# A change to a kernel

A Trainium2 kernel in Tile. Each change is traced through the code before it is run; then its result is given, and at the end why.

## The inputs

The reference program's inputs, by name, type and shape:

~~~text
x: float32 [8, 512, 32, 32]
L0_conv_Wq: float32 [512, 512]
L0_conv_bq: float32 [512]
L0_conv_Wk: float32 [512, 512]
L0_conv_bk: float32 [512]
L0_conv_Wv: float32 [512, 512]
L0_conv_bv: float32 [512]
L0_conv_Wp: float32 [512, 512]
L0_conv_bp: float32 [512]
L1_conv_g_w: float32 [256, 512]
L1_conv_g_b: float32 [256]
L1_conv_theta_w: float32 [256, 512]
L1_conv_theta_b: float32 [256]
L1_conv_phi_w: float32 [256, 512]
L1_conv_phi_b: float32 [256]
L1_conv_W_w: float32 [512, 256]
L1_conv_W_b: float32 [512]
L1_conv_gamma: float32 [512]
L1_conv_beta: float32 [512]
~~~

## The kernel

This version passes the check below. Parts that the changes do not touch are left out, as marked.

~~~python
from contextlib import ExitStack
import concourse.bass as bass
import concourse.tile as tile
from concourse import mybir
from concourse.masks import make_identity
from concourse._compat import with_exitstack
F32 = mybir.dt.float32
I32 = mybir.dt.int32
AF = mybir.ActivationFunctionType
ALU = mybir.AluOpType
AX = mybir.AxisListType
PSUM = bass.MemoryType.PSUM
# ... lines 13 to 17 left out
def attention_nonlocal_kernel(tc: tile.TileContext, a: dict, out: bass.AP):
# ... lines 19 to 22 left out
def unshifted(ctx: ExitStack, tc: tile.TileContext, a: dict, out: bass.AP):
    nc = tc.nc
    B, C, H, W = a["x"].shape
    N = H * W
    CC = C // P
    NB = N // P
# ... lines 29 to 32 left out
    CI = a["WgT"].shape[1]
# ... lines 34 to 39 left out
    xp = ctx.enter_context(tc.tile_pool(name="xp", bufs=2))
    mats = ctx.enter_context(tc.tile_pool(name="mats", bufs=1))
    wr = ctx.enter_context(tc.tile_pool(name="wr", bufs=4))
    wf0 = ctx.enter_context(tc.tile_pool(name="wf0", bufs=2))
    w3 = ctx.enter_context(tc.tile_pool(name="w3", bufs=3))
    foldp = ctx.enter_context(tc.tile_pool(name="foldp", bufs=1))
    ring = ctx.enter_context(tc.tile_pool(name="ring", bufs=12))
    psum = ctx.enter_context(tc.tile_pool(name="psum", bufs=1, space=PSUM))
    dram = ctx.enter_context(tc.tile_pool(name="dram", bufs=1, space=DRAM))
    x_v = a["x"].rearrange("b (cc p) h w -> b p cc (h w)", p=P)
    out_v = out.rearrange("b (cc p) h w -> b p cc (h w)", p=P)
    def pe(ins):
        tc.keep_in_program_order(ins)
    dve = sp = pe
    free = ["s0", "s1", "s2", "s3"]
    def bank(tag, name):
        return psum.tile([P, 2, 512], F32, tag=tag, name=name)
    def next_bank(name):
        free.append(free.pop(0))
        return bank(free[-1], name)
# ... lines 60 to 70 left out
    turned = {n: a[n].rearrange("(c p) f -> p c f", p=P) for n in ("WqT", "WvT", "WkT", "WpT", "WgT")}
    theta, phi = (a[n].rearrange("(c p) f -> p c f", p=P) for n in ("WthetaT", "WphiT"))
    kept, corner = {}, {}
    def quarter(name, m, k):
        ks = slice(k * CC // 2, (k + 1) * CC // 2)
        if name == "tp":
            return (theta, phi)[m][:, ks, :]
        half = turned[name].shape[2] // 2
        return turned[name][:, ks, m * half:(m + 1) * half]
    def weight_sums(w, a21, which=(3, 4, 5, 6), pin=lambda ins: None, engine=None):
        for to, l, r, op in ((3, a21, w[2], ALU.add), (4, w[3], w[0], ALU.subtract),
                             (5, w[0], a21, ALU.subtract), (6, w[1], w[4], ALU.subtract)):
            if to in which:
                pin((engine or nc.vector).tensor_tensor(w[to], l, r, op))
    plan = []
    for b in range(1, B):
        plan += ["WqT", "WvT", "WkT", "WpT", "tp"] + (["WgT"] if b < B - 1 else [])
    plan += ["WgT", "WpT", "tp", "WgT"]
    loaded, ahead = [], {"unit": [], "first": []}
    PAIRS = ((1, 6), (3, 4), (5, 2))
    UNITS = {"WqT": PAIRS, "WkT": PAIRS, "WvT": PAIRS, "WpT": ((1, 2), (3, 4, 5), (6,)), "tp": ((1, 2), (3, 4, 5), (6,)),
             "WgT": (range(7),)}
    WIDTH = 14 * P
    class Weights:
        def __init__(self, name):
            self.name, self.half, self.at, self.extra, self.tiles = name, quarter(name, 0, 0).shape[2], {}, {}, {}
            self.shape = (P, 7, 2, self.half)
        def __getitem__(self, at):
            if not isinstance(at, tuple):
                return self.at[at]
            return self.at[at[1]][(slice(None), *at[2:])]
        def blocks(self, n):
            return (0,) if n == "first" else UNITS[self.name][n]
        def roomy(self, n):
            return len(self.blocks(n)) == 2 or self.name == "WpT" and self.blocks(n) == (6,)
        def place(self, n, t):
            size, to = 2 * self.half, 0
            blocks = self.blocks(n)
            for i in blocks:
                self.at[i] = t[:, to:to + size].rearrange("p (k f) -> p k f", k=2)
                to += size
                if self.roomy(n):
                    self.extra[i] = t[:, to:to + 3 * P].rearrange("p (i f) -> p i f", i=3)
                    to += 3 * P
            self.tiles[n] = t[:, :to]
            return blocks
        def whole(self, n):
            t = self.tiles[n]
            if not self.roomy(n):
                return t
            return t.rearrange("p (b f) -> p b f", b=len(self.blocks(n)))[:, :, :2 * self.half]
        def inner(self, i):
            a, extra = self.at[i], self.extra[i]
            return [a[:, 0, :P], a[:, 1, :P], a[:, 1, P:], a[:, 0, P:], extra[:, 0], extra[:, 1], extra[:, 2]]
    def fetch(w, n, t=None, dma=None):
        dma, name = dma or nc.sync, w.name
        if t is None:
            t = wf0.tile([P, 2 * w.half], F32, tag="w0", name=f"w0_{name}") if n == "first" else \
                wr.tile([P, WIDTH], F32, tag="w", name=f"w_{name}_{n}")
        blocks = w.place(n, t)
        if name in kept:
            of = kept["plain" if w.last else name][n]
            sp(dma.dma_start(w.whole(n) if w.last else w.tiles[n], of))
            return
        if n == 0:
            corner[name] = block(f"a21_{name}")[:, :, :w.half]
            sp(dma.dma_start(corner[name], quarter(name, 1, 0)))
        for i, m, k in ((0, 0, 0), (1, 0, 1), (2, 1, 1)):
            if i in blocks:
                sp(dma.dma_start(w[i], quarter(name, m, k)))
    def objects():
        for n, name in enumerate(plan):
            w = Weights(name)
            w.last = name == "WpT" and n == len(plan) - 3
            loaded.append(w)
            ahead["unit"] += [(w, i) for i in range(len(UNITS[name]))]
            if 0 not in UNITS[name][0]:
                ahead["first"].append((w, "first"))
    def load_w(what="unit", times=1):
        for _ in range(times):
            if ahead[what]:
                fetch(*ahead[what].pop(0))
    def weights(name, sums_done=False, pin=lambda ins: None):
        w = loaded.pop(0)
        assert w.name == name
        if name not in kept and name != "tp":
            if not sums_done:
                weight_sums(w, corner[name], pin=pin)
            keep("plain" if name == "WpT" else name, w)
        return w
    def keep(name, w, which=None):
        kept.setdefault(name, {})
        for n in w.tiles if which is None else which:
            t = w.whole(n) if name == "plain" else w.tiles[n]
            kept[name][n] = dram.tile(list(t.shape), F32, tag=f"kept_{name}_{n}", name=f"kept_{name}_{n}")
            nc.sync.dma_start(kept[name][n], t)
    def inner_weights(w, i):
        a11, a12, a22, a21, s2, s3, s4 = w.inner(i)
# ... lines 169 to 171 left out
    def nest(w, i):
        for one in inner_weights(w, i):
            one()
    def keep_inner(w):
        keep(w.name, w, ("first",))
        for n, blocks in enumerate(UNITS[w.name]):
            for i in blocks:
                for one in inner_weights(w, i):
                    one()
            keep(w.name, w, (n,))
    def join_bias(t):
        t = t.rearrange("p (a n) -> p a n", a=2)
        def get(c, to):
            return lambda: nc.sync.dma_start(t[:, to, :], turned["WpT"][:, c, :])
        def more(c):
            return lambda: nc.vector.scalar_tensor_tensor(t[:, 0], t[:, 1], bv[:, c:c + 1], t[:, 0], ALU.mult, ALU.add)
        return {9: get(0, 0), 10: get(1, 1), 14: lambda: nc.vector.tensor_scalar(t[:, 0], t[:, 0], bv[:, 0:1], 1.0,
                                                                               ALU.mult, ALU.mult),
                15: more(1), 17: get(2, 1), 22: more(2), 25: get(3, 1), 30: more(3)}
# ... lines 191 to 197 left out
    def data_sums(quarters, name, which=(1, 2, 3, 4), **how):
        data = dict(zip(("11", "12", "21", "22"), quarters), name=name)
        more_sums(data, which, **how)
        return data
    def more_sums(data, which, pin=lambda ins: None, engine=None):
        for i in which:
            l, r = {1: ("12", "11"), 2: ("22", "t1"), 3: ("22", "12"), 4: ("21", "t2")}[i]
            if f"t{i}" not in data:
                data[f"t{i}"] = block(f"t{i}_{data['name']}")
            pin((engine or nc.vector).tensor_tensor(data[f"t{i}"], data[l], data[r], ALU.subtract))
    def inner_sums(data, which, pin=lambda ins: None, engine=None):
        for one in inner_parts(data, which, pin, engine):
            one()
    def inner_parts(data, which, pin=lambda ins: None, engine=None):
        d, name = data[which], f"{which}_{data['name']}"
        b11, b12, b21, b22 = (d[:, k, h * 256:(h + 1) * 256] for k in range(2) for h in range(2))
        t = block(f"i_{name}").rearrange("p a (b n) -> p (a b) n", b=2)
        data[f"inner {which}"] = {"11": b11, "21": b21, "22": b22, **{f"t{i + 1}": t[:, i] for i in range(4)}}
        return [lambda i=i, l=l, r=r: pin((engine or nc.vector).tensor_tensor(t[:, i], l, r, ALU.subtract))
                for i, (l, r) in enumerate(((b12, b11), (b22, t[:, 0]), (b22, b12), (b21, t[:, 1])))]
    def quarters_of(t):
        return [t[:, k * CC // 2:(k + 1) * CC // 2, h * 512:(h + 1) * 512] for k in range(2) for h in range(NH)]
    SEVEN = (("11", 0, "11", 0, (("11", True),)), ("s1t1", 3, "t1", 1, (("22", True),)),
             ("s2t2", 4, "t2", 0, (("12", True),)), ("s4", 6, "22", 1, (("12", False),)),
             ("s3t3", 5, "t3", 0, (("22", False),)), ("12", 1, "21", 2, (("11", False),)),
             ("t4", 2, "t4", 0, (("21", True),)))
    EARLY = (SEVEN[0], SEVEN[5], *SEVEN[1:4], ("s3t3", 5, "t3", 0, (("22", False), ("21", True))),
# ... lines 225 to 234 stand in the diff
        for n, (outer, of, q, begins) in enumerate(goes_to):
            a, d = w.inner(outer), data[f"inner {of}"]
            pair = slots[::-1] if n % 2 else slots
            begun = set()
            for _, wi, di, s, reads in SEVEN:
                ps = pair[s % 2 if s < 2 else 1][:, s // 2, n % 2 * 256:(n % 2 + 1) * 256]
                start = s not in begun
                begun.add(s)
                if positions_out:
                    ps = ps.rearrange("p (i f) -> p i f", f=P)
                    for i in range(2):
                        pe(nc.tensor.matmul(ps[:, i, :], d[di][:, i * P:(i + 1) * P], a[wi], start=start and not i,
                                            stop=True, skip_group_check=True))
                else:
                    pe(nc.tensor.matmul(ps, a[wi], d[di], start=start, stop=True, skip_group_check=True))
                for to, is_first in reads:
                    i, j = int(to[0]) - 1, int(to[1]) - 1
                    if positions_out:
                        to = q, i, j
                    else:
                        c, at = rows(q).start + i, cols(q).start + j * 256
                        to = slice(c, c + 1), slice(at, at + 256)
                    (first if is_first and begins else add)(to, ps)
                yield
    def seven(name, w, data, positions_out, first, add, between=None, early=False,
              by_chunk=False, inner=None):
        nk, half = w.shape[2], w.shape[3]
        tags = list(free)
        free[:] = [tags[3], tags[1], tags[0], tags[2]] if early else [tags[3], tags[1], tags[2], tags[0]]
        slots, begun = {}, set()
        steps, counts = iter(()), iter(())
        if inner:
            free[:] = [tags[1], tags[2], tags[3], tags[0]]
            products, goes_to, counts = INNER[inner]
            counts = iter(counts)
# ... lines 270 to 281 stand in the diff
                parts = [(ps.rearrange("p h (i f) -> p (h i) f", f=half)[:, i, :], i * half // 512,
                          lambda k, i=i: d[:, k, i * P:(i + 1) * P], lambda k: w[:, wi, k, :])
                         for i in range(512 // P)]
            else:
                parts = [(ps[:, m, :], m, lambda k, m=m: w[:, wi, k, m * P:(m + 1) * P], lambda k: d[:, k, :])
                         for m in range(half // P)]
            work = [(*part, k) for part in parts for k in range(nk)]
            if by_chunk and what in ("11", "s1t1"):
                work.sort(key=lambda one: one[4])
            for i, (to_ps, at, lhsT, rhs, k) in enumerate(work):
                pe(nc.tensor.matmul(to_ps, lhsT(k), rhs(k), start=(s, at) not in begun, stop=(k == nk - 1),
                                    skip_group_check=True))
# ... lines 294 to 300 stand in the diff
    ORDER = "0a 0b 1a 2a 2b 1b 5a 4a 5b 4b 3a 3b 6a 6b".split()
    def six(name, w, data, positions_out, at, begin, third, fills, by_scalar=False):
        fills = dict(fills)
        shape = [P, 4, 256] if positions_out else [P, 2, 512]
        temps = {}
        def to(q):
            if q[0] != "T":
                return at(q)
            if q not in temps:
                temps[q] = w3.tile(shape, F32, tag="acc", name=f"{q}_{name}")
            return temps[q]
        def piece(q, i, j):
            if positions_out:
                return to(q)[:, j * 2:j * 2 + 2, i * P:(i + 1) * P]
            return to(q)[:, i, j * 256:(j + 1) * 256]
        def add(q, of, engine=None):
            dve((engine or nc.gpsimd).tensor_tensor(to(q), to(q), to(of), ALU.add))
        def plain():
            d = data["11"]
            for half in range(2):
                ps = next_bank(f"{name}_0_{half}")[:, 0, :]
                if positions_out:
                    ps = ps.rearrange("p (i f) -> p i f", f=256)
                for i in range(2 if positions_out else 1):
                    for k in range(2):
                        if positions_out:
                            at = (half * 2 + i) * P
                            pe(nc.tensor.matmul(ps[:, i, :], d[:, k, at:at + P], w[:, 0, k, :],
                                                start=(k == 0 and i == 0), stop=(k == 1), skip_group_check=True))
                        else:
                            pe(nc.tensor.matmul(ps, w[:, 0, k, half * P:(half + 1) * P], d[:, k, :],
                                                start=(k == 0), stop=(k == 1), skip_group_check=True))
                for q in ("T6", "11"):
                    at_ = to(q)[:, half * 2:half * 2 + 2, :] if positions_out else to(q)[:, half, :]
                    begin(at_, ps, half)
            load_w("first")
        plain()
        for one in fills.pop("plain", ()):
            one()
        for n, pair in enumerate(SIX):
            if n == 2:
                add("12", "22")
                add("12", "T6")
                for one in fills.pop("middle", ()):
                    one()
            slots = [next_bank(f"{name}_in_{n}_{i}") for i in range(4)]
            free[:] = [free[2], free[3], free[0], free[1]]
            begun = set()
            for step, which in enumerate(ORDER):
                _, wi, di, chain, reads = SEVEN[int(which[0])]
                m = "ab".index(which[1])
                outer, of, q = pair[m]
                a, d = w.inner(outer)[wi], data[f"inner {of}"][di]
                ps = slots[m if not chain else 2 + m][:, chain // 2, :256]
# ... lines 355 to 363 left out
                for (i, j), is_first in reads:
                    i, j = int(i) - 1, int(j) - 1
                    if is_first and q == "T7":
                        third(piece(q, i, j), ps, piece("T6", i, j), i)
                    elif is_first and q not in ("11", "T6"):
# ... lines 369 to 371 left out
                for one in fills.pop((n, step), ()):
                    one()
            load_w()
# ... lines 375 to 383 left out
    def add_to(t, pin=lambda ins: None):
        def add(q, ps):
            at = t[:, rows(q), cols(q)]
            pin(nc.vector.tensor_tensor(at, at, ps if len(ps.shape) == 3 else ps.unsqueeze(1), ALU.add))
        return add
    xt = xp.tile([P, CC, N], F32, tag="x", name="x_0")
# ... lines 390 to 392 left out
    w_first.place("first", wf0.tile([P, C], F32, tag="w0", name="w0_WqT"))
    for n in range(3):
        w_first.place(n, wr.tile([P, WIDTH], F32, tag="w", name=f"w_WqT_{n}"))
    corner["WqT"] = block("a21_WqT")[:, :, :C // 2]
    for x_part, w_part in (((0, 1, 0), (w_first[0], 0, 0, 0, 1)), ((1, 2, 0), (w_first[0], 0, 0, 1, 2)),
# ... lines 398 to 400 left out
        at = slice(h * 512, (h + 1) * 512)
        nc.sync.dma_start(xt[:, c0:c1, at], x_v[0, :, c0:c1, at])
# ... lines 403 to 405 left out
    ps = next_bank("warm_ps")[:, 0, :]
# ... lines 407 to 409 left out
    early = mats.tile([P, 4096], F32, tag="o", name="w_early"), foldp.tile([P, 4096], F32, tag="fold", name="w_early2")
    for n, t in (("first", early[1][:, WIDTH:]), (0, early[0][:, :WIDTH]), (1, early[0][:, WIDTH:2 * WIDTH]),
                 (2, early[1][:, :WIDTH])):
        fetch(wk, n, t)
    fetch(wv, "first")
# ... lines 415 to 419 left out
    stats = const.tile([P, CC, B * NH, 6], F32, tag="stats", name="stats")
# ... lines 421 to 427 left out
        for at in (i * 4, P // 4 + 16 + i * 4):
# ... lines 429 to 431 left out
    spill = [dram.tile([P, CC, N], F32, tag=f"spill{b}", name=f"spill{b}") for b in range(B - LATE + 1)]
    spill_g = {b: dram.tile([P, IC, N + C], F32, tag=f"spillg{b}", name=f"spillg{b}")
               for b in range(B - LATE, B - 1)}
    def halves(t):
        return t.rearrange("p (h n) -> p h n", h=NH)
    def heads_of(b, what, w, bias, data, pin=lambda ins: None, steps=None, fills=None, **how):
        t = mats.tile([P, CC, N], F32, tag=what, name=f"{what}_{b}")
        if fills is not None:
            def begin(to, ps, i):
                nc.scalar.activation(to, ps, AF.Identity, bias=bias[:, i:i + 1])
            def third(to, ps, of, i):
                if what == "q":
                    nc.scalar.activation(to, ps, AF.Identity, bias=steps[:, i:i + 1])
                else:
                    dve(nc.vector.scalar_tensor_tensor(to, ps, steps[:, i:i + 1], of, ALU.add, ALU.add))
            six(f"p{what}_{b}", w, data, False, lambda q: t[:, rows(q), cols(q)], begin, third, fills,
                what == "q")
            return t
        def first(q, ps):
            for m in range(2):
                c = rows(q).start + m
                if how.get("early") and q == "21":
# ... lines 454 to 456 left out
        seven(f"p{what}_{b}", w, data, False, first, add_to(t, pin), **how)
        return t
    def values(b, w, data, fills=None):
# ... lines 460 to 464 left out
        if fills is not None:
            six(f"pv_{b}", w, data, True, at,
                lambda to, ps, _: nc.scalar.copy(to, ps),
                lambda to, ps, of, _: dve(nc.vector.tensor_tensor(to, of, ps, ALU.add)), fills)
            return v
        seven(f"pv_{b}", w, data, True, lambda q, ps: nc.scalar.copy(at(q), as_v(ps)),
              lambda q, ps: dve(nc.vector.tensor_tensor(at(q), at(q), as_v(ps), ALU.add)))
        return v
    def attention(b, q, k, v, near_end, make_f=None):
# ... lines 474 to 481 left out
        def scores(i):
            u, m = steps[i]
            p, h = units[u]
            ps = bank(tags[(0, 1, 3)[i] if i < 3 else (i + 1) % 2], f"ps_{b}_{u}_{m}")
# ... lines 486 to 491 left out
            e = block(f"e_{b}_{u}_{m}")
            nc.scalar.activation(e, ps, AF.Exp, scale=SCALE)
            es[u, m] = e
            if m == 1:
                accs[u] = w3.tile([P, 2, 512], F32, tag="acc", name=f"acc_{b}_{u}")
                nc.vector.tensor_tensor(accs[u], es[u, 0], e, ALU.add)
            elif m > 1:
                ins = nc.vector.tensor_tensor(accs[u], accs[u], e, ALU.add)
                if i == len(steps) - 1 and not make_f:
                    dve(ins)
# ... lines 502 to 505 left out
        def weighted(i):
            u, m = steps[i]
            p, _ = units[u]
            if m == 0:
                sums[u] = bank(tags[2 + u % 2], f"po_{b}_{u}")
            ps, e = sums[u], es.pop((u, m))
# ... lines 512 to 516 left out
            if m == NB - 1:
# ... lines 518 to 520 left out
                ins = nc.vector.tensor_tensor(part(u), part(u), ps[:, 1, :], ALU.add)
                if i == len(steps) - 1 and not make_f:
                    dve(ins)
# ... lines 524 to 527 left out
        def spread(u, pin=lambda ins: None, meanwhile=lambda: None):
            g, i = divmod(u, 4)
            acc = accs.pop(u).rearrange("p j n -> p (j n)")
# ... lines 531 to 543 left out
        def in_tiles(ps, sums):
            of = P // 4
            for n, (lhsT, t) in enumerate(sums):
                for i in range(4):
                    pe(nc.tensor.matmul(ps[i * of:(i + 1) * of, :], lhsT, t[:, i * 256:(i + 1) * 256],
                                        start=(n == 0), stop=(n == len(sums) - 1), skip_group_check=True))
        def all_denominators(ps):
            t = folded.pop("t")
# ... lines 552 to 559 left out
            own.append((slice(b * 64, (b + 1) * 64), d.rearrange("x (y n) -> (x y) n", y=4)))
            return d.rearrange("(j k x) m -> j k (x m)", j=2, k=2)
        def denominators(g, ps):
# ... lines 563 to 568 left out
            d = dram.tile([16, 256], F32, tag=f"last{g}", name=f"den_d_{b}_{g}")
            (nc.scalar if g else nc.sync).dma_start(d, ri.rearrange("(x s) n -> x s n", s=8)[:, 0, :])
            own.append((slice(b * 64 + g * 32, b * 64 + (g + 1) * 32), d.rearrange("x (y n) -> (x y) n", y=8)))
# ... lines 572 to 574 left out
                rows["all"] = foldp.tile([P, 8, 512], F32, tag="fold", name=f"r_{b}")
# ... lines 576 to 578 left out
        def normalize(d):
            def product(at, of, engine=None):
                dve((engine or nc.vector).tensor_tensor(at, at, of, ALU.mult))
# ... lines 582 to 598 left out
        for i in range(len(steps) + LAG):
            if make_f and i == 2:
                make_f(bank(tags[2], f"pf_{b - 1}"))
            if i < len(steps):
                scores(i)
            if not make_f or i in (len(steps) - 5, len(steps) - 3):
                near_end(i)
            if i >= LAG:
                weighted(i - LAG)
            if b == 0 and i == 8:
                aside = join_bias(folded["t"][:, 3, :])
            if b == 0 and i > 8 and i in aside:
                aside[i]()
            if b == 0 and 10 <= i < 34:
                aside_weights[i - 10]()
            if b == 0 and i == 34:
                keep("WvT", wv)
                load_w("first")
                load_w(times=3)
            if make_f and i == 46:
                first_den = denominators(0, bank(tags[2], f"den_{b}_0")[:, 0, :])
        free[:] = tags
        if make_f:
            return o["o"], lambda ps: denominators(1, ps), lambda d: normalize((first_den, d))
        return o["o"], all_denominators, normalize
    def project(b, xt, w, between, data, x1):
        def first(q, ps):
            if isinstance(q[0], slice):
                ps = ps.unsqueeze(1)
            for m in range(ps.shape[1]):
                c = rows(q).start + m
                at = xt[:, c, cols(q)]
                ins = nc.vector.scalar_tensor_tensor(at, ps[:, m, :], bp[:, c:c + 1], at, ALU.add, ALU.add)
                if b == B - 1 and q in ("11", "22"):
                    dve(ins)
        nest = 0 < b < B - 1
        plain_add = add_to(xt, dve if nest else lambda ins: None)
        def add(q, ps):
            if nest and q == "22":
                more_sums(x1, (1,), dve)
            plain_add(q, ps)
            if nest and q == "22":
                more_sums(x1, (2,), dve)
        seven(f"pp_{b}", w, data, False, first, add, between, early=b == B - 1 and "later", inner="p" if nest else None)
    tps = []
    def load_tpb(b):
        t = w3.tile([P, N], F32, tag="acc", name=f"tpb_{b}")[:, :2 * CI].rearrange("p (k i f) -> p k i f", k=2, i=1)
        for k, n in enumerate(("theta_b", "phi_b")):
            sp(nc.sync.dma_start(t[:, k, 0, :], a[n].partition_broadcast(P)))
        return t
    def theta_phi(b, w, data, tpb, between):
        tp = mats.tile([P, NB, 2 * CI], F32, tag="o", name=f"tp_{b}")
        tps[:] = [tp]
        def at(q):
            if isinstance(q, tuple):
                q, i, j = q
                m, c = (int(q[1]) - 1) * NB // 2 + j * NB // 4, (int(q[0]) - 1) * CI + i * P
                return tp[:, m:m + NB // 4, c:c + P]
            return tp[:, (int(q[1]) - 1) * NB // 2:int(q[1]) * NB // 2, (int(q[0]) - 1) * CI:int(q[0]) * CI]
        def as_tp(q, ps):
            return ps if isinstance(q, tuple) else ps.rearrange("p h (i f) -> p (h i) f", f=CI)
        def first(q, ps):
            to, of = at(q), tpb[:, int((q[0] if isinstance(q, tuple) else q)[0]) - 1]
            if isinstance(q, tuple):
                of = of[:, :, q[1] * P:(q[1] + 1) * P]
            ins = nc.vector.tensor_tensor(to, as_tp(q, ps), of.to_broadcast(list(to.shape)), ALU.add)
            if q == "11" or b:
                dve(ins)
        def add(q, ps):
            ins = nc.vector.tensor_tensor(at(q), at(q), as_tp(q, ps), ALU.add)
            if b:
                dve(ins)
        def sums():
            if "t3" not in data:
                for i in (4,) if b else (3, 4):
                    more_sums(data, (i,), dve, nc.gpsimd if b else None)
            if b:
                for of in ("t4", "21"):
                    inner_sums(data, of, dve, nc.gpsimd)
        def third_sum():
            if "t3" not in data:
                more_sums(data, (3,), dve)
        seven(f"ptp_{b}", w, data, True, first, add, {0: sums, **({1: third_sum} if b else {}), **between}, inner="tp" if b else None)
        return tp
    def f_sums(b, tp, k0):
        name = f"{'phi' if k0 else 'theta'}_{b}"
        both = block(f"s0_{name}"), block(f"s1_{name}")
        t = [both[i // 2][:, i % 2, :].rearrange("p (i f) -> p i f", f=P) for i in range(4)]
        c1, c2 = ([tp[:, h * NB // 2:(h + 1) * NB // 2, k0 + c * P:k0 + (c + 1) * P] for h in range(2)]
# ... lines 688 to 696 left out
        for to, l, r, op in ops:
# ... lines 698 to 701 left out
        at = [ps[:, i // 4, i % 4 * P:(i % 4 + 1) * P] for i in range(7)]
        for to, l, r in zip(at, ("11", "s2", "12", "s3", "s1", "22", "s4"), ("11", "s2", "21", "s3", "s1", "s4", "22")):
# ... lines 704 to 709 left out
        for to, l, r, op in ((u, f11, at[1], ALU.add), (f11, f11, at[2], ALU.add), (f22, u, at[3], ALU.add),
                             (f12, u, at[4], ALU.add), (f21, f22, at[5], ALU.add), (f22, f22, at[4], ALU.add),
                             (f12, f12, at[6], ALU.add)):
            dve(nc.vector.tensor_tensor(to, l, r, op))
        return f
    def make_f(b, tp, ps):
        f = block("f").rearrange("p a n -> p (a n)")[:, :IC * CI].rearrange("p (c d) -> p c d", c=IC)
        ps = ps[:, 0, :].rearrange("p (c d) -> p c d", c=IC)
        for c in range(IC):
            for i in range(NB):
                pe(nc.tensor.matmul(ps[:, c, :], tp[:, i, c * P:(c + 1) * P], tp[:, i, CI:],
# ... lines 721 to 723 left out
    def nonlocal_(b, xt, data, f, wg, before_wf, between=None, theta=None, tp=None):
        scaled = theta is None
        if theta:
            phi = f_sums(b, tp, CI)
# ... lines 728 to 730 left out
        g = [w3.tile([P, N], F32, tag="acc", name=f"g_{b}_{d}") for d in range(IC)]
# ... lines 732 to 736 left out
        def first(q, ps):
            d = int(q[0]) - 1
            if between and q == "21":
# ... lines 740 to 742 left out
        seven(f"pg_{b}", wg, data, False, first,
              lambda q, ps: nc.vector.tensor_tensor(part(q), part(q), ps[:, 0, :], ALU.add),
              between or {4 if theta else 5: f_meanwhile}, early=bool(between))
# ... lines 746 to 748 left out
        for d in range(IC):
            ps = next_bank(f"pwf_{b}_{d}")[:, 0, :]
# ... lines 751 to 753 left out
        if b >= B - LATE:
            late[b] = xt, g, [wf[:, d, :] for d in range(IC)]
            return
        half = C // 2
        ws = block(f"ws_{b}")
        w = [wf[:, 0, :half], wf[:, 1, :half], wf[:, 1, half:]] + [ws[:, i, j * half:(j + 1) * half]
# ... lines 760 to 763 left out
        for to, l, r in ((t[0], b12, b11), (t[1], b22, t[0]), (t[2], b22, b12), (t[3], b21, t[1])):
            nc.vector.tensor_tensor(to, l, r, ALU.subtract)
        for to, l, r, op in ((3, wf[:, 0, half:], w[2], ALU.add), (4, w[3], w[0], ALU.subtract),
                             (5, w[0], wf[:, 0, half:], ALU.subtract)):
            nc.vector.tensor_tensor(w[to], l, r, op)
        class Blocks:
            shape = (P, 7, 1, half)
            def __getitem__(self, at):
                _, i, k, m = at
                return w[i][:, m]
        def first_z(q, ps):
            for m in range(2):
                c = rows(q).start + m
                at = xt[:, c, cols(q)]
                ins = nc.vector.scalar_tensor_tensor(at, ps[:, m, :], wb[:, c:c + 1], at, ALU.add, ALU.add)
                if q == "11":
                    dve(ins)
        data = {"11": b11, "21": b21, "22": b22, "t1": t[0], "t2": t[1], "t3": t[2], "t4": t[3]}
        data = {n: d.rearrange("p (k n) -> p k n", k=1) for n, d in data.items()}
        seven(f"pz_{b}", Blocks(), data, False, first_z, add_to(xt),
              {0: lambda: dve(nc.vector.tensor_tensor(w[6], w[1], w[4], ALU.subtract))})
        for oc in range(CC):
            for h in range(NH):
                nc.vector.bn_stats(stats[:, oc, b * NH + h, :], xt[:, oc, h * 512:(h + 1) * 512])
            nc.sync.dma_start(spill[b][:, oc, :], xt[:, oc, :])
    late, z, own = {}, {}, []
    def put_away(b):
        xt, g, wf = late[b]
        spill_dma = sp if b == B - 2 else lambda ins: None
# ... lines 793 to 795 left out
    def take_back(b):
        ts = [wr.tile([P, WIDTH], F32, tag="w", name=f"gwf_{b}_{d}")[:, :N + C] for d in range(IC)]
# ... lines 798 to 805 left out
    def reload_chunks(b):
        z[b] = []
        for cc in range(CC):
            t = block(f"z_{b}_{cc}").rearrange("p h n -> p (h n)")
            nc.sync.dma_start(t, spill[b][:, cc, :])
            z[b].append(t)
    def late_unit(b, oc, h0=0, h1=NH, sums_now=True):
        _, g, wf = late[b]
        t = z[b][oc]
        ps = next_bank(f"pz_{b}_{oc}_{h0}")[:, :h1 - h0, :]
# ... lines 816 to 828 left out
    def last_z():
        order = [B - LATE, B - 1, *range(B - LATE + 1, B - 1)]
        for oc in range(CC):
            images = order if oc else [B - 1]
# ... lines 833 to 836 left out
    def begin(oc):
        dve(nc.vector.bn_aggr(mv[:, oc, :], stats[:, oc, :, :].rearrange("p s k -> p (s k)")))
        std, shift = (small.tile([P, 1], F32, tag=n, name=f"{n}_{oc}") for n in ("gs", "shift"))
# ... lines 840 to 854 left out
    b11, b12, b21, b22 = quarters_of(xt)
    t = [block(f"t{i}_x_0") for i in range(4)]
    w, a21 = w_first, corner["WqT"]
    for to, l, r, op in (*((one[:, c], two[:, c], three[:, c], op) for c in range(2) for one, two, three, op in (
                             (t[0], b12, b11, ALU.subtract), (w[3], a21, w[2], ALU.add))),
                         (w[4], w[3], w[0], ALU.subtract), (t[1], b22, t[0], ALU.subtract),
                         (w[6], w[1], w[4], ALU.subtract), (t[2], b22, b12, ALU.subtract),
                         (w[5], w[0], a21, ALU.subtract), (t[3], b21, t[1], ALU.subtract)):
        dve(nc.vector.tensor_tensor(to, l, r, op))
    data = {"11": b11, "21": b21, "22": b22, "t1": t[0], "t2": t[1], "t3": t[2], "t4": t[3], "name": "x_0"}
    q = heads_of(0, "q", w, bq, data, dve, early=True, by_chunk=True)
    bv, bp, gb, wb, gamma, beta = (load_col(n, nc.sync) for n in ("bvc", "bp", "gb", "Wb", "gamma", "beta"))
    weight_sums(wk, corner["WkT"], pin=dve)
    keep_inner(w_first)
    fetch(wv, 1)
    fetch(wv, 2)
    objects()
    load_w("first")
    load_w()
    k = heads_of(0, "k", wk, bk, data, dve)
    weight_sums(wv, corner["WvT"])
    keep_inner(wk)
    v = values(0, wv, data)
    aside_weights = [one for blocks in PAIRS for i in blocks for one in inner_weights(wv, i)]
    dq, dk = (const.tile([P, CC // 2], F32, tag=n, name=n) for n in ("dq", "dk"))
    for to, of in ((dq, bq), (dk, bk)):
        dve(nc.vector.tensor_tensor(to, of[:, CC // 2:], of[:, :CC // 2], ALU.subtract))
    dve(nc.vector.tensor_scalar(ngamma, gamma, -1.0, 1.0, ALU.mult, ALU.mult))
    held = {}
    AT = (22, 25, 28, *(32 + 8 * n // 5 for n in range(16)))
# ... lines 885 to 890 stand in the diff
        if not last:
            nxt["data"] = data_sums(quarters_of(nxt["x"]), f"x_{b + 1}", ())
            sums += [lambda i=i: more_sums(nxt["data"], (i,), dve) for i in (1, 2, 3)]
        def inner_one_by_one(data, of):
            parts = []
            def one(n):
                if not n:
                    parts.extend(inner_parts(data, of, dve))
                parts[n]()
            return [lambda n=n: one(n) for n in range(4)]
        if not last:
            for of in ("21", "22", "t1", "t2"):
                sums += inner_one_by_one(nxt["data"], of)
        def near_end(i):
            if not last:
                if i in AT:
                    sums[AT.index(i)]()
            elif "data" not in nxt:
                nxt["data"] = data_sums(quarters_of(held["x"]), f"x1_{b - 1}_again", (1,))
            elif "t2" not in nxt["data"]:
                more_sums(nxt["data"], (2,))
            else:
                more_sums(nxt["data"], (3, 4), dve)
        def held_f(ps):
            held["f"] = make_f(b - 1, held["tp"], ps)
        o, denominators, normalize = attention(b, q, k, v, near_end, held_f if last else None)
        between = None
        if not last:
            data = nxt["data"]
            t3, t4 = (inner_one_by_one(data, of) for of in ("t3", "t4"))
            q = heads_of(b + 1, "q", weights("WqT"), bq, data, dve, steps=dq, fills={
                "plain": [lambda: more_sums(data, (4,), dve), *t3],
                (0, 0): t4[:1], (0, 3): t4[1:2], (0, 13): t4[2:3], (1, 0): t4[3:],
                "middle": [lambda: nxt.update(products=normalize(denominators(next_bank(f"den_{b}"))))]})
            products = nxt["products"]
            v = values(b + 1, weights("WvT"), data, fills={(0, 13): products[:2], (1, 13): products[2:]})
            kept_o = foldp.tile([P, 4, N], F32, tag="fold", name=f"t_o_{b}")
            nxt["o"] = data_sums(quarters_of(o), f"o_{b}", ())
            nxt["o"].update({f"t{i + 1}": kept_o[:, i, :].rearrange("p (a n) -> p a n", a=2) for i in range(4)})
            o_sums = [lambda i=i: more_sums(nxt["o"], (i,), dve, nc.gpsimd) for i in range(1, 5)]
            if b:
                more = [lambda of=of: inner_sums(nxt["o"], of, dve, nc.gpsimd) for of in ("21", "t4", "22")]
            else:
                w_p = loaded[1]
                more = [lambda i=i: weight_sums(w_p, corner["WpT"], (i,), dve, nc.gpsimd) for i in (3, 4, 5)]
            k = heads_of(b + 1, "k", weights("WkT"), bk, data, dve, steps=dk, fills={
                (0, 13): [*o_sums, *(more if b else ())], (1, 13): () if b else more,
                (2, 0): () if b else [lambda: weight_sums(w_p, corner["WpT"], (6,), dve, nc.gpsimd)]})
        else:
            nonlocal_(b - 1, held["x"], nxt["data"], held["f"], weights("WgT"), lambda: None,
                      {4: lambda: nxt.update(d=denominators(next_bank(f"den_{b}_1")[:, 0, :]))})
            z[b - 1] = [held["x"][:, cc, :] for cc in range(CC)]
            between = {4: late_unit(b - 1, 0, sums_now=False)}
            nxt["o"] = data_sums(quarters_of(o), f"o_{b}", ())
            for n, one in enumerate(normalize(nxt["d"])):
                one()
                if n % 2:
# ... lines 948 to 958 stand in the diff
        x1 = data_sums(quarters_of(xt), f"x1_{b}", ())
        project(b, xt, w, between, nxt["o"], x1)
        if b == 0:
            w_p = w
            kept["WpT"] = dict(kept["plain"])
            keep("WpT", w_p, (2,))
        load_w("first")
        load_w(times=3 if b else 2)
        if b == B - LATE:
            for cc in range(CC):
                nc.sync.dma_start(spill[b][:, cc, :], xt[:, cc, :])
        data = x1
        if last or not b:
            more_sums(data, (1, 2, 3, 4) if last else (1, 2))
        if last:
            reload_chunks(B - LATE)
        elif b > B - LATE and b != B - 2:
            z[b] = [xt[:, cc, :] for cc in range(CC)]
        of_theta = []
        w = weights("tp")
        between = {} if last else {4 if b else 5: lambda: b < B - 2 and of_theta.append(f_sums(b, tps[0], 0))}
        if b == 0:
            weight_sums(w, corner["tp"], (3, 4, 5), dve)
            between.update({1: lambda: weight_sums(w, corner["tp"], (6,), dve), 2: lambda: nest(w_p, 1),
                            3: lambda: nest(w_p, 2)})
        tp = theta_phi(b, w, data, tpb, between)
        if b == 0:
# ... lines 986 to 996 stand in the diff
                z[b] = [xt[:, cc, :] for cc in range(CC)]
                reload(4, mats, "o")
                take_back(B - LATE + 1)
        if last:
            take_back(B - LATE)
        if b == B - 2:
            held.update(x=xt, tp=tp)
        else:
            nonlocal_(b, xt, data, lambda ps: make_f(b, tp, ps), weights("WgT"), before_wf,
                      theta=of_theta[0] if of_theta else None, tp=tp)
            load_w()
            if b in spill_g:
                put_away(b)
        xt = nxt.get("x")
    both = block("sane")
    dens, sane = both[:, 0, :], both[:, 1, :]
    for to, d in own:
        nc.sync.dma_start(dens[:, to], d)
    last_z()
    good = const.tile([P, 1], F32, tag="good", name="good")
    dve(nc.vector.tensor_scalar(sane, dens, 1.0 / SANE, 1.0, ALU.is_ge, ALU.mult))
    dve(nc.vector.scalar_tensor_tensor(sane, dens, SANE, sane, ALU.is_le, ALU.mult))
    dve(nc.vector.tensor_reduce(good, sane, AX.X, ALU.min))
    ps = next_bank("count")[:, 0, :]
# ... lines 1021 to 1026 left out
def shifted(ctx: ExitStack, tc: tile.TileContext, a: dict, out: bass.AP):
    nc = tc.nc
    B, C, H, W = a["x"].shape
    N = H * W
    CC, NB, NH, D = C // P, N // P, N // 512, C // HEADS
    CI = a["WgT"].shape[1]
    IC = CI // P
    const = ctx.enter_context(tc.tile_pool(name="gconst", bufs=1))
    work = ctx.enter_context(tc.tile_pool(name="gwork", bufs=1))
# ... lines 1036 to 1038 left out
    dram = ctx.enter_context(tc.tile_pool(name="gdram", bufs=1, space=DRAM))
    x_v = a["x"].rearrange("b (cc p) h w -> b p cc (h w)", p=P)
    out_v = out.rearrange("b (cc p) h w -> b p cc (h w)", p=P)
    def load_w(name):
        k, m = a[name].shape
        t = const.tile([P, k // P, m], F32, tag=name, name=f"g_{name}")
        nc.sync.dma_start(t, a[name].rearrange("(c p) f -> p c f", p=P))
        return t
# ... lines 1047 to 1054 left out
    wq, wk, wv, wp, wth, wph, wg, ww = (
        load_w(n) for n in ("WqT", "WkT", "WvT", "WpT", "WthetaT", "WphiT", "WgT", "WwT"))
# ... lines 1057 to 1062 left out
    stats_d = dram.tile([B, P, CC, NH, 6], F32, tag="stats", name="g_stats")
    def mm(n, pairs, name):
        ps = ps1.tile([P, 512], F32, tag="mm", name=name)
# ... lines 1066 to 1068 left out
    def image(b):
        xt = work.tile([P, CC, N], F32, tag="x", name="g_x")
        nc.sync.dma_start(xt, x_v[bass.ds(b, 1)].rearrange("b p cc n -> p (b cc) n"))
        v = work.tile([P, NB, C], F32, tag="v", name="g_v")
        o = work.tile([P, CC, N], F32, tag="o", name="g_o")
        for i in range(NB):
            ps = mm(C, [(xt[:, c, i * P:(i + 1) * P], wv[:, c, :]) for c in range(CC)], "g_pv")
            nc.vector.tensor_tensor(v[:, i, :], ps, bv, ALU.add)
        for p in range(HEADS // 2):
# ... lines 1078 to 1080 left out
            for h in range(NH):
                s = slice(h * 512, (h + 1) * 512)
                ps = mm(512, [(wq[:, c, co], xt[:, c, s]) for c in range(CC)], "g_pq")
                nc.vector.tensor_scalar(q[:, s], ps, bq[:, p:p + 1], float(D) ** -0.5, ALU.add, ALU.mult)
                ps = mm(512, [(wk[:, c, co], xt[:, c, s]) for c in range(CC)], "g_pk")
# ... lines 1086 to 1111 left out
        for oc in range(CC):
            for h in range(NH):
                s = slice(h * 512, (h + 1) * 512)
                ps = mm(512, [(wp[:, c, oc * P:(oc + 1) * P], o[:, c, s]) for c in range(CC)], "g_pp")
                nc.vector.scalar_tensor_tensor(
                    xt[:, oc, s], ps, bp[:, oc:oc + 1], xt[:, oc, s], ALU.add, ALU.add)
        th = work.tile([P, NB, CI], F32, tag="v", name="g_th")
        ph = work.tile([P, NB, CI], F32, tag="o", name="g_ph")
        for t, w, bias in ((th, wth, thb), (ph, wph, phb)):
            for i in range(NB):
                ps = mm(CI, [(xt[:, c, i * P:(i + 1) * P], w[:, c, :]) for c in range(CC)], "g_ptp")
# ... lines 1123 to 1128 left out
        for d in range(IC):
            for h in range(NH):
                s = slice(h * 512, (h + 1) * 512)
                ps = mm(512, [(wg[:, c, d * P:(d + 1) * P], xt[:, c, s]) for c in range(CC)], "g_pg")
# ... lines 1133 to 1138 left out
        for oc in range(CC):
            for h in range(NH):
                s = slice(h * 512, (h + 1) * 512)
                ps = mm(512, [(wf[:, d, oc * P:(oc + 1) * P], g[:, d, s]) for d in range(IC)], "g_pz")
                nc.vector.scalar_tensor_tensor(
                    xt[:, oc, s], ps, wb[:, oc:oc + 1], xt[:, oc, s], ALU.add, ALU.add)
                nc.vector.bn_stats(st[:, oc, h, :], xt[:, oc, s])
        nc.sync.dma_start(out_v[bass.ds(b, 1)].rearrange("b p cc n -> p (b cc) n"), xt)
        nc.sync.dma_start(stats_d[bass.ds(b, 1)].rearrange("b p c h k -> p (b c) h k"), st)
    with tc.For_i(0, B, 1) as b:
        image(b)
    stats = const.tile([P, B, CC, NH, 6], F32, tag="stats", name="g_stats_all")
    nc.sync.dma_start(stats, stats_d.rearrange("b p c h k -> p b c h k"))
    mv = const.tile([P, CC, 2], F32, tag="mv", name="g_mv")
    for cc in range(CC):
        one = work.tile([P, B, NH, 6], F32, tag="one", name="g_one")
# ... lines 1155 to 1161 left out
    with tc.For_i(0, B, 1) as b:
        t = work.tile([P, CC, N], F32, tag="x", name="g_z")
        at = out_v[bass.ds(b, 1)].rearrange("b p cc n -> p (b cc) n")
# ... lines 1165 to 1170 left out
def kernel(**inputs):
# ... lines 1172 to 1181 left out
    given = {
# ... lines 1183 to 1186 left out
        "WpT": turned(inputs[l0 + "Wp"]),
# ... lines 1188 to 1213 left out
~~~

## The check

Each version is built for the chip and then run in the instruction-level simulator with its race detector on. The run must end, and the outputs must be finite and agree with the reference within bounds. A version can fail by a data race, a semaphore race, a deadlock, NaN or inf, wrong values, a read of memory that it has not written, or a refusal by the build. The simulator fills memory that was never written with NaN and refuses most reads of bytes that still belong to an earlier tile. Tile gives a tile its slot at its first write; tiles of one tag take their slots in the order in which the code first writes them, while other ready work may be reordered; a deadlock over slots is found when the kernel is built.

## Change 1, to the kernel above

~~~diff
--- before.py
+++ after.py
@@ -225,10 +225,11 @@
              ("t4", 2, "t4", 2, (("21", False),)))
     LATER = (EARLY[0], EARLY[2], EARLY[1], *EARLY[3:])
     FIVE = (SEVEN[0], SEVEN[1], SEVEN[2], SEVEN[3], ("s3t3", 5, "t3", 0, (("22", False), ("21", False))))
-    FOUR = (SEVEN[0], ("s1t1", 3, "t1", 1, (("22", True), ("12", True))), ("s2t2", 4, "t2", 0, (("12", False),)),
-            FIVE[4])
+    FOUR = (SEVEN[0], ("s1t1", 3, "t1", 1, (("22", True), ("12", True))),
+            ("s2t2", 4, "t2", 0, (("12", False), ("22", False), ("21", False))),
+            ("s3t3", 5, "t3", 2, (("22", False), ("21", False))))
     INNER = {"p": (FOUR, ((1, "21", "11", False), (2, "t4", "21", True), (6, "22", "12", False)),
-                   [0] * 4 + [2] * 10 + [1]),
+                   [0] * 4 + [2] * 10 + [1, 0]),
              "tp": (FIVE, ((2, "t4", "21", True), (1, "21", "11", False)), [0] * 24 + [1] * 14)}
     def nested(name, w, data, tags, first, add, goes_to, positions_out):
         slots = [bank(tag, f"{name}_in_{tag}") for tag in tags]
@@ -270,12 +271,13 @@
             steps = nested(name, w, data, tags[2:], first, add, goes_to, positions_out)
         else:
             products = LATER if early == "later" else EARLY if early else SEVEN
+        waiting = []
         def read(reads, ps):
             for to, is_first in reads:
-                (first if is_first else add)(to, ps)
+                waiting.append(lambda to=to, is_first=is_first: (first if is_first else add)(to, ps))
         for n, (what, wi, di, s, reads) in enumerate(products):
             if s not in slots or early and what == "t4":
-                slots[s] = bank(tags[s], f"{name}_{s}_{n}")
+                slots[s] = bank(tags[s % 2 if inner else s], f"{name}_{s}_{n}")
                 begun -= {one for one in begun if one[0] == s}
             ps, d = slots[s], data[di]
             if positions_out:
@@ -294,7 +296,11 @@
                 begun.add((s, at))
                 for _ in range(next(counts, 0)):
                     next(steps)
+                    if waiting:
+                        waiting.pop(0)()
             read(reads, ps)
+            while waiting and (inner != "p" or n in (0, 3)):
+                waiting.pop(0)()
             if between and n in between:
                 between[n]()
     SIX = (((1, "21", "11"), (6, "22", "12")), ((3, "t1", "22"), (4, "t2", "T6")), ((5, "t3", "T7"), (2, "t4", "21")))
@@ -885,6 +891,11 @@
     for b in range(B):
         last = b == B - 1
         nxt = {}
+        if b == 1:
+            nest(w_tp, 1)
+            nest(w_tp, 2)
+            keep("tp", w_tp, (0,))
+            load_w()
         if not last:
             nxt["x"] = load_x(b + 1)
         sums = []
@@ -948,11 +959,13 @@
                     more_sums(nxt["o"], (n // 2 + 1,), dve)
             between[1] = lambda: more_sums(nxt["o"], (3, 4), dve)
             load_w()
+            tpb = load_tpb(b)
             put_away(b - 1)
             for i, tag in enumerate("vqk"):
                 reload(i, mats, tag)
             reload(3, foldp, "fold")
-        tpb = load_tpb(b)
+        if not last:
+            tpb = load_tpb(b)
         w = weights("WpT", sums_done=True)
         if b == 0:
             between = {4: lambda: nest(w, 6)}
@@ -986,11 +999,9 @@
             keep("WpT", w_p, (0,))
             load_w()
             keep("tp", w, ("first", 1, 2))
-            for i in (1, 2):
-                nest(w, i)
-            keep("tp", w, (0,))
+            w_tp = w
         load_w("first")
-        load_w(times=3)
+        load_w(times=3 if b else 2)
         def before_wf():
             if last:
                 late_unit(B - LATE, 0)
~~~

### Trace

1. The hunks, in order.
 - FOUR: s2t2 now adds to "12", "22" and "21". s3t3 moves from chain 0 to chain 2. The "p" counts gain a trailing 0.
 - `seven`: reads go into a list `waiting`. The PSUM tag becomes `tags[s % 2 if inner else s]`.
 - The matmul loop pops one waiting read after each nested step. After a product, the list is emptied unless `inner == "p"` and n is 1 or 2.
 - Start of b == 1: `nest(w_tp, 1)`, `nest(w_tp, 2)`, `keep("tp", w_tp, (0,))`, `load_w()`. These touch pool `wr` and DRAM tag kept_tp_0.
 - `load_tpb(b)` for the last image moves before `put_away` (pool `w3`, tag "acc").
 - End of b == 0: the nests and the keep leave, `w_tp = w` arrives, and `load_w` runs 2 times, not 3.

2. Arithmetic of FOUR. Chain 0 holds P11, then P11 + s2t2 = U2. The old s3t3 continued chain 0, giving U3 = U2 + s3t3, added to "22" and "21". Now U2 goes to 12, 22 and 21, and s3t3 alone goes to 22 and 21. The sums are 22 = s1t1 + U2 + s3t3 and 21 = nested t4 + U2 + s3t3, the same as before. In `project`, `first` also adds into xt (`at, ps, bp, at`), so which of first or add comes earlier does not change the value. The algebra holds.

3. Does `add` misbehave now that "22" is added twice by FOUR? In `project`, `q == "22"` emits `more_sums(x1, (1,))`, the add, then `more_sums(x1, (2,))`. Nested adds pass slice tuples, so only FOUR's own adds trigger it. The first call computes t1 and t2 from partial xt. The second, at s3t3, overwrites them, since `f"t{i}" not in data` allocates only once. At the second call "11" and "12" are complete. The values survive, at the price of extra work and an earlier ring slot.

4. Counts for "p". `bv` is read at columns 0 to 3, which fits CC = 4 and C = 512. So half = 256, parts = half // P = 2, nk = 2, giving 4 matmuls per product and 16 over FOUR. The counts are four 0s, ten 2s, one 1 and one 0: 21 steps, and the generator yields 3 * 7 = 21 times. The added 0 equals the default of `next(counts, 0)`.

5. Run of `seven` with inner "p" (b = 1, since `nest = 0 < b < B - 1`).
 - n=0: matmuls 0-3 into slots[0] = bank(tags[0]); the read is queued and flushed at once.
 - n=1: matmuls 4-7 into slots[1] = bank(tags[1]); nested steps 1-8; nothing is waiting. Then first(22) and first(12) are queued and not flushed.
 - n=2: s = 0 is already in slots, so s2t2 accumulates in the tags[0] tile, matmuls 8-11. Steps 9 and 10 pop first(22) and first(12); the steps reach 16. Then add(12), add(22) and add(21) are queued, all reading the tags[0] tile. n = 2 is not in (0, 3), so none is emitted.
 - n=3: s = 2 is not in slots, so `slots[s] = bank(tags[s % 2 ...])` asks for a new tile of tags[0]. Matmul 12 is its first write. Only afterwards come step 17, add(12), step 18, add(22), step 19, add(21).

6. Is there a second slot for tags[0]? The pool is `tile_pool(name="psum", bufs=1, space=PSUM)`, and each `bank` is [P, 2, 512] F32: 4 KiB, two 2 KiB banks. Four tags fill the 8 banks the Trainium skill gives per partition. One tag has one slot, so the new tile must wait until every accessor of the old tags[0] tile is done, add(12), add(22) and add(21) among them.

7. Can those three adds run before matmul 12? Step 17 lies in the third outer product, `(6, "22", "12", False)`, whose steps are 15 to 21. Its third inner product is s2t2, which reads "12": it adds a [P, 256] piece into the outer "12" quarter. add(12) is emitted next and reads and writes that whole quarter of xt in place, so it depends on step 17's add. Both are also pinned on the Vector queue through `add_to(xt, dve if nest ...)`.

8. Can step 17's matmul run before matmul 12? Both go through `pe(...)`, which calls `tc.keep_in_program_order(ins)`, and matmul 12 is written first; `next(steps)` comes after it in the loop body. The Trainium skill also says MATMULs start and complete in program order and that only LDWEIGHTS is pulled ahead. So step 17 stays behind matmul 12.

9. The loop of waits: matmul 12 waits for the tags[0] slot; the slot waits for add(12); add(12) waits for step 17's add; that waits for step 17's matmul; that waits behind matmul 12. Nothing optional stands in it. Might the old tile have been released already, its accumulation being closed by stop=True? The adds read `ps` bound to the old tile when `read` queued them, so they are accessors of the old tile and hold the slot.

10. Might "tp" show the same? FIVE uses chains 0 and 1 only, and with `inner != "p"` the list is emptied after every product, so no read is left over a new bank. Plain SEVEN and EARLY also flush each time and keep tags[s]. These close.

11. The b == 1 hunk. `w_tp` is set in the b == 0 branch. kept_tp_0 is written by `keep("tp", w_tp, (0,))` before the `load_w()` after it. `kept["tp"]` already exists from `keep("tp", w, ("first", 1, 2))`, so a fetch of unit 0 ahead of that keep would raise a KeyError. The next tp comes well down `plan`, behind the q, v, k and p units, so that does not arise. The wr slot of unit 0 is held longer, matched by one fewer load at b == 0. `inner_weights` is partly left out and not judged.

12. The last-image tpb is first written before `put_away` and the reloads. The w3 tag has three slots; g of the earlier image is released by `put_away(b - 1)`, partly left out. This place is open, but it comes later than b = 1.

13. Ranking: the cycle of step 9 is certain on every schedule at the first middle image, and it concerns slots, so the build should find it before any value is produced. The values and counts hold up. Forecast: a deadlock over the tags[0] PSUM slot in `project` with inner "p".

Verdict before the run: it deadlocks (chance of passing: 4 in 100).

### Result

The version deadlocked.

~~~text
DeadlockException: Deadlock detected!
Tile x_3_3790 (needed by I-3791, InstDMACopy from kernel.py::65) is waiting for a slot of tag 'x' of pool 'xp' (bufs=2); all of that tag's slots are held by x_1_428, x_2_2124.
Tile pp_1_2_3_3501 (needed by I-3502, InstMatmult from kernel.py::294) is waiting for a slot of tag 's0' of pool 'psum' (bufs=1); all of that tag's slots are held by pp_1_0_0_3447.
Tile w_tp_2_3531 (needed by I-3532, InstDMACopy from kernel.py::133) is waiting for a slot of tag 'w' of pool 'wr' (bufs=4); all of that tag's slots are held by w_WpT_1_3369, w_WpT_2_3403, w_tp_0_3440, w_tp_1_3529.
If the tiles on a line above must be live at the same time, raise bufs= for their tag or give some of them another tag.
  line 1221, in kernel: with tile.TileContext(nc) as tc:
~~~

## Trying a fix

Steps 5 to 9 found it. pp_1_2_3_3501 is the new s3t3 bank of `project` for b = 1, waiting for tag s0. pp_1_0_0_3447, the U2 bank, holds it until the three adds deferred past matmul 12 have run. The flush must include n = 2.

~~~diff
--- before.py
+++ after.py
@@ -300,5 +300,5 @@
                         waiting.pop(0)()
             read(reads, ps)
-            while waiting and (inner != "p" or n in (0, 3)):
+            while waiting and (inner != "p" or n in (0, 2, 3)):
                 waiting.pop(0)()
             if between and n in between:
~~~

The adds of U2 are now emitted before matmul 12, behind nested step 16, so the slot waits only for earlier work. The two reads of s1t1 stay spread over steps 9 and 10. The extra `more_sums` is overwritten once all 21 steps are done. The x and w lines likely follow from this block. Open risks are the held wr unit, the ring slots taken earlier and the last image's tpb in acc, which the first deadlock may hide. Chance of passing: 80 in 100.

The patched version passed the check.

The pass bears out the message: with the reads of U2 emitted before matmul 12, the deadlock over s0 is gone. It proves neither the w_tp hunk nor the tpb move alone, and the version was not run on a chip. The patch cures the fault and keeps FOUR. It gives up interleaving three adds with steps 17 to 19. The doubled `more_sums` call in `project` could still be mended. That the x and wr lines merely followed was partly a guess at left-out lines; the pass, with only the flush changed, bears it out.

## Why change 1 failed

A slot is freed only after every accessor of its tile, and instructions pinned in program order keep that order; both follow from the code and the message. Before the change, s3t3 continued chain 0, so no second tile of that tag was asked for in this call; the reads were also emitted at once.

On a chip. The build stops while the instructions are being ordered, so no program exists and nothing reaches a chip.

The trace in hindsight. The forecast was right, and for the right cause; steps 5 to 9 decided it. Recounted: 16 matmuls; counts of four 0s, ten 2s, one 1 and one 0 give 21 steps, of which 16 come before s3t3.

Steps 11 and 12 leaned on left-out lines. The patched version keeps both the moved nests and the earlier tpb of the last image, and it passed with them. The second trigger of `more_sums` from step 3 ran as well: it is repeated work, and the check found no fault in its values.

To carry over. When reads of a PSUM tile are deferred past matmuls, check whether a new tile that needs the same slot is first written before those reads, and whether the reads wait, by their data or by the order of their own queue, for work that is held behind that write.
